# A change to a kernel

A Trainium2 kernel in raw Bass. Each change is traced through the code before it is run; then its result is given, and at the end why.

## The inputs

From the reference program:

~~~python
kernel_name = 'mk_sandwich_d1_jaxref_r4_9d0476'
~~~

The reference program's inputs, by name, type and shape:

~~~text
L0_attn_x: float32 [4, 1024, 256]
L0_attn_W_dq: float32 [64, 256]
L0_attn_W_uq: float32 [256, 64]
L0_attn_W_dkv: float32 [64, 256]
L0_attn_W_uk: float32 [256, 64]
L0_attn_W_uv: float32 [256, 64]
L0_attn_W_o: float32 [256, 256]
L0_ffn_Wg: float32 [256, 8]
L0_ffn_gamma: float32 [8, 256]
L0_ffn_beta: float32 [8, 256]
L0_ffn_W1: float32 [8, 256, 1024]
L0_ffn_b1: float32 [8, 1024]
L0_ffn_W2: float32 [8, 1024, 256]
L0_ffn_b2: float32 [8, 256]
~~~

## The kernel

This version passes the check below. Parts that the changes do not touch are left out, as marked.

~~~python
from contextlib import ExitStack
import numpy as np
import concourse.bass as bass
from concourse import mybir
F32 = mybir.dt.float32
F32R = mybir.dt.float32r
BF16 = mybir.dt.bfloat16
ALU = mybir.AluOpType
ACT = mybir.ActivationFunctionType
AX = mybir.AxisListType
P = 128
B, T, C = 4, 1024, 256
N = B * T
NH, HS, KVL = 16, 16, 64
CT = C // P
CH = 512
NCH = T // CH
TC = CH // P
TB = T // P
GH = 4
NG = NH // GH
# ... lines 22 to 25 left out
SCRATCH = "Internal"
def settle(eng, passed):
    eng.sem_inc(passed, 1)
class Store:
    def __init__(self, nc, ctx, tag):
        self.nc, self.ctx, self.tag = nc, ctx, tag
    def sb(self, name, shape, dt=F32):
        return self.ctx.enter_context(self.nc.sbuf_tensor(f"{self.tag}_{name}", shape, dt))
    def ps(self, name, shape, dt=F32):
        return self.ctx.enter_context(self.nc.psum_tensor(f"{self.tag}_{name}", shape, dt))
    def sem(self, name):
        return self.ctx.enter_context(self.nc.semaphore(f"{self.tag}_{name}"))
NSL = NG
E, F = 8, 1024
HALF_W = C * F // P
# ... lines 41 to 53 left out
def load_group(sp, d, slots, b, g):
    slot = g % NSL
# ... lines 56 to 67 left out
def project(nc, d, keep, slots):
    with ExitStack() as ctx:
# ... lines 70 to 85 left out
        rstd = s.sb("rstd", [P, 2, TC])
# ... lines 87 to 97 left out
        w_in = s.sem("w_in")
# ... lines 99 to 102 left out
        consts = s.sem("consts")
# ... lines 104 to 107 left out
        stored = [s.sem(f"stored{u}") for u in range(2)]
# ... lines 109 to 301 left out
STEPS = [(c, j, p) for c, j in BLOCKS for p in range(2)]
# ... lines 303 to 305 left out
def max_units():
    out = []
    def add(heads, pieces):
# ... lines 309 to 334 left out
def bank_jobs():
# ... lines 336 to 343 left out
    out, step, done = [[] for _ in STEPS], 0, 0
# ... lines 345 to 356 left out
def attend(nc, d, keep, slots):
    with ExitStack() as ctx:
# ... lines 359 to 368 left out
        ot = s.sb("ot", [P, CH])
        sums = s.sb("sums", [P, 2, TC, GH, VW])
# ... lines 371 to 386 stand in the diff
        bank_read = [s.sem(f"bank_read{i}") for i in range(NBK)]
        raw_in, split_hi, split_lo, split_out = (s.sem(n) for n in ("raw_in", "split_hi", "split_lo", "split_out"))
        pm_done, nh_hi, nh_done = (s.sem(n) for n in ("pm_done", "nh_hi", "nh_done"))
# ... lines 390 to 407 left out
        with nc.Block() as block:
            @block.sync
            def _(sp):
                def max_rows(g, b, n):
                    sp.wait_ge(bank_read[n % NBK], turns(b, n) + 1)
                    slot = g % NSL
                    for h in range(GH):
                        r = 64 * (h % 2) + KR
                        sp.dma_start(qg[slot][r:r + 2, h // 2, :].bitcast(F32).rearrange("k (t q) -> k t q", q=P),
                                     mt[h * 2 * TB:(h + 1) * 2 * TB, :].bitcast(F32)).then_inc(m_in[slot], 16)
# ... lines 418 to 424 left out
                def fetch_raw(expert, which):
                    if which == 0:
                        sp.dma_start(raw[:].rearrange("p (k f) -> p k f", k=CT),
                                     d["w1"][bass.ds(expert, 1)].rearrange("o (k p) f -> (o p) k f", p=P)).then_inc(raw_in, 16)
                    else:
                        sp.dma_start(raw[:].rearrange("p (k c) -> p k c", c=C),
                                     d["w2"][bass.ds(expert, 1)].rearrange("o (k p) c -> (o p) k c", p=P)).then_inc(raw_in, 16)
                def keep_split(b, g):
# ... lines 433 to 436 left out
                    sp.wait_ge(split_out, at(b, g, 32, 32))
                    if ahead(b, g, 1):
# ... lines 439 to 445 stand in the diff
                            sp.wait_ge(pv_done, at(b, g, NB, NPT))
                            load_group(sp, d, slots, b, g + 3)
# ... lines 448 to 469 stand in the diff
                    half = 1 - c
                    dst = y[:, b * NG + g + c, half * TC:(half + 1) * TC, :].rearrange("p t (h w) -> p t h w", h=GH)
# ... lines 472 to 474 left out
                    pool.tensor_tensor(dst, got[:, :, :, 0:HS], rec[:, c].unsqueeze(3).to_broadcast([P, TC, GH, HS]),
                                       ALU.mult).then_inc(y_done, 1)
                def clear(b, g, blk):
# ... lines 478 to 481 left out
                    pool.affine_select(square, square, [[0, GH], [1, P]], ALU.is_ge, 0.0, base=0,
                                       channel_multiplier=-1).then_inc(masked, 1)
                def split(b, g):
                    pool.wait_ge(raw_in, at(b, g, 16, 16))
                    for n in range(2):
                        part = slice(n * HALF_W // 2, (n + 1) * HALF_W // 2)
                        pool.tensor_copy(raw_hi[:, part], raw[:, part]).then_inc(split_hi, 1)
                    for n in range(2):
                        part = slice(n * HALF_W // 2, (n + 1) * HALF_W // 2)
# ... lines 491 to 506 left out
            def _(pe):
                pe.nop().then_inc(pv_done, NPT)
# ... lines 509 to 513 left out
                def unit(b, g, m, out):
                    heads, pieces = UNITS[m]
                    slot = g % NSL
                    if m == 0:
                        pe.wait_ge(loaded[slot], at(b, g // NSL * NSL, LOADS, NSL * LOADS + ONES))
# ... lines 519 to 544 left out
                def scores(b, g, k):
                    c, j, p = STEPS[k]
                    slot, out = g % NSL, ps_s[k % 2]
                    if k == 0:
                        pe.wait_ge(m_in[slot], at(b, g // NSL * NSL, 16, 64))
# ... lines 550 to 555 left out
                def values(b, g, blk):
                    c, j = BLOCKS[blk]
                    slot = g % NSL
                    if blk in DIAG:
                        pe.wait_ge(masked, at(b, g, len(DIAG), DIAG.index(blk) + 1))
# ... lines 561 to 588 left out
            def _(act):
                act.nop().then_inc(ex_done, 2)
                act.nop().then_inc(y_done, 2)
                def fill_mt(b, g, half, n, at_b):
                    act.wait_ge(bank_made[n % NBK], turns(at_b, n) + 1)
                    if half == 1:
                        act.nop().then_inc(bank_read[n % NBK], 1)
# ... lines 596 to 610 left out
                def body(b):
                    for g, steps in enumerate(numbered(b)[0]):
                        for k, (c, j, p) in enumerate(STEPS):
# ... lines 614 to 617 left out
                            act.activation(pt[:, blk % NPT, 2 * p:2 * p + 2, off:CH], ps_s[k % 2][:, :, off:CH],
                                           ACT.Exp, scale=HS ** -0.5).then_inc(ex_done, 1)
# ... lines 620 to 634 left out
            def _(dve):
                def unit(b, g, m, src):
                    heads, pieces = UNITS[m]
                    _, _, keys, place = pieces[0]
# ... lines 639 to 661 left out
                def job(b, g, what, n):
                    kind, more, m = what
# ... lines 664 to 683 left out
K = 2
FT = F // P
XT = 256
# ... lines 687 to 702 stand in the diff
        mv = s.sb("mv", [P, 3, TB, 2])
        veps = s.sb("veps", [P, 3, TB])
        rstd = s.sb("rstd", [P, 3, TB])
# ... lines 706 to 708 left out
        xfT = s.sb("xfT", [P, 2, CT, P])
        wg = s.sb("wg", [P, CT, E])
# ... lines 711 to 717 stand in the diff
        best = s.sb("best", [P, TB, 8])
        order = s.sb("order", [P, TB, 8], mybir.dt.uint32)
        which = s.sb("which", [P, K, TB])
        pick = s.sb("pick", [P, K, TB, E])
        taken = s.sb("taken", [P, TB, E], BF16)
        part = s.sb("part", [P, E])
        total = s.sb("total", [P, E], BF16)
        assert TILES <= 256
        efirst = s.sb("efirst", [P, E])
# ... lines 727 to 738 stand in the diff
        hit = s.sb("hit", [P, K, TB, E])
        slot_f = s.sb("slot_f", [P, K, TB])
        de = s.sb("de", [P, TILES])
# ... lines 742 to 749 left out
        ps_r = s.ps("ps_r", [P, TB, E])
        ps_n = s.ps("ps_n", [P, E])
# ... lines 752 to 757 stand in the diff
            s.sem(n) for n in ("ve_done", "yn_done", "x1_done", "xf_done", "xh_done"))
        turned, turn_kept, gated, ranked, weights_in, slots_in, gb_made = (
            s.sem(n) for n in ("turned", "turn_kept", "gated", "ranked", "weights_in", "slots_in", "gb_made"))
        exp_done, scattered, picked, owned, xf_kept, root_done = (
            s.sem(n) for n in ("exp_done", "scattered", "picked", "owned", "xf_kept", "root_done"))
        counting, counted, pad_known, padded, rows_known = (
            s.sem(n) for n in ("counting", "counted", "pad_known", "padded", "rows_known"))
        def tile(buf, b, t):
            return buf[:, bass.ds(b * TB + t, 1), :].rearrange("p o c -> p (o c)")
        def head_tile(b, t):
            return y[:, bass.ds(b * NG + 1, NG), t, :]
        def by_group(buf, t):
            return buf[:, t].rearrange("p (g w) -> p g w", g=NG)
        with nc.Block() as block:
            @block.sync
# ... lines 773 to 791 stand in the diff
                pool.memset(mhalf[:], -0.5).then_inc(consts, 1)
# ... lines 793 to 802 stand in the diff
                    settle(pool, keep["passed"])
                    pool.tensor_scalar(veps[:, n], mv[:, n, :, 1], MOE_EPS if n == 2 else LN_EPS, None, ALU.add
                                       ).then_inc(ve_done, 1)
                    pool.tensor_scalar(nmean[:, n], mv[:, n, :, 0], -1.0, None, ALU.mult).then_inc(ve_done, 1)
                    pool.wait_ge(ve_done, call * 2 + 2)
                    pool.tensor_tensor(rstd[:, n], veps[:, n], mhalf[:], ALU.pow).then_inc(root_done, 1)
                    pool.wait_ge(root_done, call + 1)
                    pool.tensor_tensor(shift[:, n], nmean[:, n], rstd[:, n], ALU.mult).then_inc(rs, 1)
                def scatter(b, first, last):
                    pool.wait_ge(slots_in, b + 1)
                    pool.wait_ge(xh_done, b + 1)
                    for n in range(first, last):
                        t, k = b * TB + n // K, n % K
                        pool.indirect_dma_start(d["xs"], bass.IndirectOffsetOnAxis(ap=slot[:, k, t:t + 1], axis=0),
                                                xh[:, t, :], None).then_inc(scattered, 16)
# ... lines 818 to 827 left out
                pool.wait_ge(scattered, 16 * K * TILES)
            @block.vector
            def _(dve):
                dve.wait_ge(consts, 3)
# ... lines 832 to 839 left out
                def residual(b):
                    dve.wait_ge(xf_in, b * 16 + 16)
                    for t in range(TB):
                        dve.wait_ge(yn_done, b * TB + t + 1)
                        dve.tensor_tensor(head_tile(b, t), tile(xf, b, t).rearrange("p (g w) -> p g w", g=NG),
                                          by_group(yn, t), ALU.add).then_inc(x1_done, 1)
                    dve.wait_ge(x1_done, b * TB + TB)
                def normalise(b, call):
                    dve.wait_ge(rs, call + 1)
                    dve.wait_ge(xf_kept, b + 1)
                    for t in range(TB):
                        dve.tensor_scalar(by_group(xb, t), head_tile(b, t), mv[:, 1, t, 0:1], rstd[:, 1, t:t + 1],
                                          ALU.subtract, ALU.mult).then_inc(xf_done, 1)
                    dve.wait_ge(xf_done, b * TB + TB)
                STEPS_B = 10
                def pick_experts(b):
                    n = 0
                    def then(ins):
                        nonlocal n
                        n += 1
                        ins.then_inc(step, 1)
                        dve.wait_ge(step, b * STEPS_B + (n + START))
# ... lines 862 to 865 left out
                    then(ins)
                    settle(dve, keep["passed"])
                    for t in range(TB):
# ... lines 869 to 874 stand in the diff
                                                which[:, k].unsqueeze(2).to_broadcast([P, TB, E]), ALU.is_equal)
                    then(ins)
                    then(dve.tensor_tensor(taken[:], pick[:, 0], pick[:, 1], ALU.add))
                    dve.nop().then_inc(picked, 1)
                    dve.wait_ge(ranked, b + 1)
                    then(dve.tensor_tensor(place[:], ps_r[:], efirst[:].unsqueeze(1).to_broadcast([P, TB, E]), ALU.add))
                    for k in range(K):
                        ins = dve.tensor_tensor(hit[:, k], pick[:, k], place[:], ALU.mult)
# ... lines 883 to 891 stand in the diff
                    dve.nop().then_inc(counting, 1)
                START = 2
# ... lines 894 to 896 left out
                def body(b):
# ... lines 898 to 900 left out
                    normalise(b, b * 3 + 1)
                    moments(2, lambda t: xb[:, t], b * 3 + 3)
# ... lines 903 to 909 stand in the diff
                with dve.Fori(1, B - 1) as b:
                    body(b)
# ... lines 912 to 916 left out
                def then(ins):
                    nonlocal n
                    n += 1
                    ins.then_inc(step, 1)
                    dve.wait_ge(step, n)
# ... lines 922 to 924 left out
                dve.nop().then_inc(pad_known, 1)
                dve.nop().then_inc(weights_in, 1)
# ... lines 927 to 931 left out
                then(dve.tensor_scalar(tiles_f[:], ps_n[:], float(XT - 1), float(XT), ALU.add, ALU.max))
                then(dve.tensor_copy(tiles_i[:], tiles_f[:]))
                then(dve.tensor_scalar(tiles_i[:], tiles_i[:], XT.bit_length() - 1, None, ALU.logical_shift_right))
                then(dve.tensor_copy(tiles_f[:], tiles_i[:]))
# ... lines 936 to 949 stand in the diff
                then(dve.tensor_reduce(edges[:], edge[:], AX.X, ALU.add))
                dve.tensor_scalar(own[:, 0], ti[:], edges[:, 0:1], None, ALU.is_ge)
                then(dve.tensor_scalar(own[:, 1], ti[:], edges[:, 1:2], None, ALU.is_lt))
                dve.tensor_tensor(own[:, 0], own[:, 0], own[:, 1], ALU.mult).then_inc(owned, 1)
# ... lines 954 to 957 left out
                dve.nop().then_inc(rows_known, 1)
# ... lines 959 to 962 left out
            def _(act):
                act.nop().then_inc(turn_kept, 2)
                act.nop().then_inc(xf_kept, 1)
# ... lines 966 to 971 left out
                def keep_batch(b, call):
                    for t in range(TB):
                        act.wait_ge(turned, b * TB + t + 1)
                        act.wait_ge(gated, b * TB + t + 1)
                        act.activation(xfT[:, t % 2], ps_x[t % 2][:], ACT.Copy).then_inc(turn_kept, 1)
# ... lines 977 to 983 stand in the diff
                    act.activation(xf[:, bass.ds(b * TB, TB), :], xb[:], ACT.Copy).then_inc(xf_kept, 1)
                norm_y(0, 0)
                with act.Fori(0, B - 1) as b:
# ... lines 987 to 989 left out
                keep_batch(B - 1, 3 * B - 1)
                act.wait_ge(weights_in, 1)
# ... lines 992 to 998 stand in the diff
                        if t < TB:
                            pe.wait_ge(xf_done, b * TB + t + 1)
# ... lines 1001 to 1018 left out
                pe.matmul(ps_n[:], ones_sq[:], total[:], start=True, stop=True).then_inc(counted, 1)
# ... lines 1020 to 1026 left out
def experts(nc, d, keep):
    with ExitStack() as ctx:
        s = Store(nc, ctx, "moe")
        ident, base, gb = keep["ident"], keep["base"], keep["gb"]
        w1 = [keep["w1_0"], [s.sb(f"w1{p}", [P, CT, F], F32R) for p in "hl"]]
# ... lines 1032 to 1038 stand in the diff
        hT = [s.sb(f"hT{p}", [P, FT, XT], F32R) for p in "hl"]
        o = s.sb("o", [P, 2, C])
        ps_x = s.ps("ps_x", [P, CT, XT])
        ps_h = [s.ps(f"ps_h{i}", [P, XT]) for i in range(4)]
        ps_o = [s.ps(f"ps_o{i}", [P, C]) for i in range(2)]
        NHB = len(ps_h)
        w_in, w_used = [keep["w_in0"], s.sem("w_in1")], s.sem("w_used")
        b_in = [s.sem(f"b_in{r}") for r in range(2)]
# ... lines 1047 to 1053 stand in the diff
                bounds = [eng.value_load(base[0:1, bass.ds(q * 2 + r, 1)], min_val=min(r, 1), max_val=NT - 1 if r == 0 else NT)
                          for r in range(3)]
                for r in range(2):
                    expert(q, r)
                    with eng.Fori(bounds[r], bounds[r + 1]) as i:
# ... lines 1059 to 1064 stand in the diff
                def tile_slots(i):
                    place = sp.value_load(keep["tile_row"][0:1, bass.ds(i, 1)], min_val=0, max_val=E * CAP // XT - 1)
                    return d["xs"][bass.ds(place * XT, XT), :].rearrange("(k p) c -> p k c", p=P)
                def fetch(slots):
                    sp.dma_start(rows[:], slots).then_inc(rows_in, 16)
# ... lines 1070 to 1114 stand in the diff
                    pe.wait_ge(xg_done, n)
                    for t in range(XT // P):
                        for k in range(CT):
# ... lines 1118 to 1120 left out
                def tile(r, i):
                    pe.wait_ge(xl_done, i + 1)
                    for f in range(FT):
                        pe.wait_ge(hf_done, i * FT + (f + 1))
                        n = 0
                        for k in range(CT):
                            for a, m in pieces:
                                ins = pe.matmul(ps_h[f % NHB][:], w1[r][a][:, k, f * P:(f + 1) * P], xT[m][:, k],
                                                start=(n == 0), stop=(n == 3 * CT - 1))
                                n += 1
                        ins.then_inc(h_made, 1)
                    turn(i + 2)
                    pe.wait_ge(o_done, i * 2 + 2)
                    for f in range(FT):
                        pe.wait_ge(hl_done, i * FT + (f + 1 + NHB))
                        for t in range(XT // P):
                            for a, m in pieces:
                                ins = pe.matmul(ps_o[t][:], hT[a][:, f, t * P:(t + 1) * P], w2[r][m][:, f],
                                                start=(f == 0 and (a, m) == pieces[0]),
                                                stop=(f == FT - 1 and (a, m) == pieces[-1]))
                    ins.then_inc(out_made, 1)
                def expert(q, r):
                    pe.wait_ge(w_in[r], q * 64 + 64)
                    settle(pe, keep["passed"])
                def leave(last):
                    pe.wait_ge(out_made, last)
                    pe.nop().then_inc(w_used, 1)
                each(pe, expert, tile, leave)
            @block.scalar
            def _(act):
                act.nop().then_inc(hf_done, NHB)
                act.nop().then_inc(xg_done, 1)
# ... lines 1153 to 1160 left out
                def tile(r, i):
                    for f in range(FT):
                        act.wait_ge(h_made, i * FT + (f + 1))
                        act.wait_ge(hl_done, i * FT + (f + 1))
                        act.activation(hf[:, f % NHB], ps_h[f % NHB][:], ACT.Relu, bias=b1[r][:, f:f + 1]).then_inc(hf_done, 1)
                    feed(bass.ds(i + 1, 1), i + 2)
                def expert(q, r):
                    act.wait_ge(b_in[r], q * 32 + 32)
                    settle(act, keep["passed"])
                each(act, expert, tile)
            @block.vector
# ... lines 1172 to 1178 stand in the diff
                feed(1)
                def tile(r, i):
                    for f in range(FT):
                        dve.wait_ge(hf_done, i * FT + (f + 1 + NHB))
                        dve.tensor_copy(hT[0][:, f], hf[:, f % NHB]).then_inc(hh_done, 1)
                        dve.wait_ge(hh_done, i * FT + (f + 1))
# ... lines 1185 to 1191 stand in the diff
                    dve.wait_ge(o_done, last * 2 + 2)
                    dve.nop().then_inc(b_used, 1)
                def expert(q, r):
                    dve.wait_ge(b_in[r], q * 32 + 32)
                    settle(dve, keep["passed"])
                each(dve, expert, tile, leave)
# ... lines 1198 to 1205 stand in the diff
        acc = s.sb("acc", [P, TILES, C])
        stats = s.sb("stats", [P, TILES, 6])
        mv = s.sb("mv", [P, TILES, 2])
        veps = s.sb("veps", [P, TILES])
        nmean = s.sb("nmean", [P, TILES])
        rstd = s.sb("rstd", [P, TILES])
        shift = s.sb("shift", [P, TILES])
        mhalf = s.sb("mhalf", [P, max(SIZES)])
        zn = s.sb("zn", [P, TILES, C])
        gathered = [s.sem(f"gathered{q}") for q in range(NQ)]
        consts, w0, w1, w2, st, ag, ve, rt, rs, zd, done, stored = (
            s.sem(n) for n in ("consts", "w0", "w1", "w2", "st", "ag", "ve", "rt", "rs", "zd", "done", "stored"))
        def part(q):
            return range(ENDS[q], ENDS[q + 1])
        with nc.Block() as block:
            @block.gpsimd
            def _(pool):
                pool.memset(mhalf[:], -0.5).then_inc(consts, 1)
                pool.wait_ge(consts, 1)
                def roots(q):
                    tiles = slice(ENDS[q], ENDS[q + 1])
                    pool.wait_ge(ag, ENDS[q + 1])
                    pool.tensor_scalar(veps[:, tiles], mv[:, tiles, 1], LN_EPS, None, ALU.add).then_inc(ve, 1)
                    pool.tensor_scalar(nmean[:, tiles], mv[:, tiles, 0], -1.0, None, ALU.mult).then_inc(ve, 1)
                    pool.wait_ge(ve, q * 2 + 2)
# ... lines 1231 to 1245 stand in the diff
                    act.activation(acc[:, t], xf[:, t], ACT.Identity, scale=wgt[:, 2, t:t + 1]).then_inc(w0, 1)
                for q in range(NQ):
                    act.wait_ge(rs, q + 1)
                    for t in part(q):
                        act.activation(zn[:, t], acc[:, t], ACT.Identity, scale=rstd[:, t:t + 1], bias=shift[:, t:t + 1]
# ... lines 1251 to 1264 stand in the diff
                                                 ).then_inc(w1, 1)
                    for t in part(q):
                        dve.wait_ge(w1, t + 1)
                        dve.scalar_tensor_tensor(acc[:, t], g[:, t, 1], wgt[:, 1, t:t + 1], acc[:, t], ALU.mult, ALU.add
                                                 ).then_inc(w2, 1)
                    for t in part(q):
                        dve.wait_ge(w2, t + 1)
                        dve.bn_stats(stats[:, t], acc[:, t]).then_inc(st, 1)
# ... lines 1273 to 1291 stand in the diff
        keep = {"ident": s.sb("ident", [P, P]), "passed": s.sem("passed"),
                "identb": s.sb("identb", [P, P], BF16), "future": s.sb("future", [P, P], BF16)}
        keep["y"] = s.sb("y", [P, B * NG + 1, TB, GH * HS])
        with ExitStack() as inner:
            slots = {part: [] for part in ("q", "k", "v", "loaded", "init")}
            add_slot(slots, Store(nc, inner, "slots"), 0)
            project(nc, d, keep, slots)
# ... lines 1299 to 1306 stand in the diff
        with ExitStack() as inner:
            w = Store(nc, inner, "weights")
            keep["w_in0"] = w.sem("in0")
# ... lines 1310 to 1314 left out
def kernel(**inputs):
# ... lines 1316 to 1320 left out
    arrays = {
# ... lines 1322 to 1324 left out
        "ident": np.eye(P, dtype=np.float32),
        "identb": np.eye(P).astype(ml_dtypes.bfloat16), "future": future.astype(ml_dtypes.bfloat16),
        "wg": w["Wg"], "before": np.triu(np.ones((P, P)), 1).astype(ml_dtypes.bfloat16),
# ... lines 1328 to 1333 stand in the diff
    nc = bacc.Bacc("TRN2", target_bir_lowering=False, num_devices=1)
    d = {}
    for name in _INS:
        arrays[name] = np.ascontiguousarray(arrays[name])
        d[name] = nc.dram_tensor(f"in_{name}", arrays[name].shape, mybir.dt.from_np(arrays[name].dtype),
                                 kind="ExternalInput").ap()
    d["qs"] = nc.dram_tensor("qs", (B, 2, NH * HS, T), F32, kind=SCRATCH).ap()
    d["ks"] = nc.dram_tensor("ks", (B, 2, NH * HS, T), F32, kind=SCRATCH).ap()
# ... lines 1342 to 1349 stand in the diff
    return r.results[0]["out_0"].reshape(B, T, C)
~~~

## The check

Each version is built for the chip and then run in the instruction-level simulator with its race detector on. The run must end, and the outputs must be finite and agree with the reference within bounds. A version can fail by a data race, a semaphore race, a deadlock, NaN or inf, wrong values, a read of memory that it has not written, or a refusal by the build. The simulator fills memory that was never written with NaN and refuses most reads of bytes that still belong to an earlier tile.

## Change 1, to the kernel above

~~~diff
--- before.py
+++ after.py
@@ -371,16 +371,13 @@
         rec = s.sb("rec", [P, 2, TC, GH])
         minus = s.sb("minus", [P, TC, GH])
         onesb = s.sb("onesb", [1, CH], BF16)
-        zeros = s.sb("zeros", [P, C])
         raw = s.sb("raw", [P, HALF_W])
         raw_hi = s.sb("raw_hi", [P, HALF_W], F32R)
-        blank_rows = NT * XT // (B * NG)
-        assert blank_rows % P == 0
         ps_s = [s.ps(f"ps_s{i}", [P, 2, CH]) for i in range(2)]
         ps_m = [s.ps(f"ps_m{i}", [P, CH]) for i in range(NBK)]
         ps_o = s.ps("ps_o", [P, CH])
         m_in = [s.sem(f"m_in{g}") for g in range(NSL)]
-        started, masked, blank = s.sem("started"), s.sem("masked"), s.sem("blank")
+        started, masked = s.sem("started"), s.sem("masked")
         st_made, ex_done, pv_done, ot_done, rec_done, y_done = (
             s.sem(n) for n in ("st_made", "ex_done", "pv_done", "ot_done", "rec_done", "y_done"))
         bank_made = [s.sem(f"bank_made{i}") for i in range(NBK)]
@@ -439,7 +436,6 @@
                         fetch_raw(b * (NG // 2) + (g + 1) // 2, (g + 1) % 2)
                 fetch_raw(0, 0)
                 max_rows(0, 0, first.index(("turn", 0, 0)))
-                sp.wait_ge(started, 2)
                 def body(b):
                     for g, steps in enumerate(numbered(b)[0]):
                         if ahead(b, g, 3):
@@ -448,22 +444,17 @@
                         if ahead(b, g, 1):
                             max_rows(g + 1, b, turn_job(steps))
                         keep_split(b, g)
-                        sp.dma_start(d["ys"][bass.ds(b * (NG * blank_rows) + g * blank_rows, blank_rows), :]
-                                     .rearrange("(p k) c -> p k c", p=P),
-                                     zeros[:].unsqueeze(1).to_broadcast([P, blank_rows // P, C])).then_inc(blank, 16)
                 with sp.Fori(0, B - 1) as b:
                     body(b)
                 body(B - 1)
-                sp.wait_ge(blank, 16 * B * NG)
             @block.gpsimd
             def _(pool):
                 pool.memset(onesb[:], 1.0).then_inc(started, 1)
-                pool.memset(zeros[:], 0.0).then_inc(started, 1)
                 pool.memset(minus[:], -1.0).then_inc(started, 1)
                 for g in range(1, NSL):
                     pool.memset(qg[g][:].bitcast(F32), 0.0).then_inc(slots["init"][g], 1)
                     pool.memset(kg[g][:].bitcast(F32), 0.0).then_inc(slots["init"][g], 1)
-                pool.wait_ge(started, 3)
+                pool.wait_ge(started, 2)
                 def divide(b, g, c, n):
                     pool.wait_ge(bank_read[n % NBK], turns(b, n) + 1)
                     pool.wait_ge(y_done, at(b, g, 2, c + 1))
@@ -687,16 +678,19 @@
 NT = K * N // XT + E
 CAP = N + XT
 MOE_EPS = 1e-6
+ROW = C + 2
 TILES = N // P
 def route(nc, d, keep):
     with ExitStack() as ctx:
         s = Store(nc, ctx, "route")
         ident = keep["ident"]
         y, xf = keep["y"], keep["xf"]
-        wgt, slot, base = keep["wgt"], keep["slot"], keep["base"]
+        wgt, base = keep["wgt"], keep["base"]
+        slot = s.sb("slot", [P, K, TILES], mybir.dt.uint32)
         gb = keep["gb"]
         w1, w2 = keep["w1_0"], keep["w2_0"]
-        xh = s.sb("xh", [P, TILES, C])
+        xh = s.sb("xh", [P, TILES, ROW])
+        home = s.sb("home", [P, TILES + XT // P])
         yn = s.sb("yn", [P, TB, C])
         xb = s.sb("xb", [P, TB, C])
         stats = s.sb("stats", [P, 3, TB, 6])
@@ -711,7 +705,7 @@
         before = s.sb("before", [P, P], BF16)
         ones = s.sb("ones", [P, TILES])
         ones_sq = s.sb("ones_sq", [P, P], BF16)
-        ei = s.sb("ei", [P, E])
+        ei = keep["ei"]
         ti = s.sb("ti", [E, NT + 2])
         gam = s.sb("gam", [E, 2, C])
         etile = s.sb("etile", [E, 1])
@@ -727,12 +721,7 @@
         place = s.sb("place", [P, TB, E])
         pad_f = s.sb("pad_f", [P, E])
         pad = s.sb("pad", [P, E], mybir.dt.int32)
-        zeros = s.sb("zeros", [P, C])
-        pick_all = s.sb("pick_all", [P, K, TILES, E])
-        slot_all = s.sb("slot_all", [P, K, TILES])
-        hit_all = s.sb("hit_all", [P, K, TILES, E])
-        moved = s.sb("moved", [P, K, TILES])
-        apart = s.sb("apart", [P, E])
+        zeros = s.sb("zeros", [P, XT // P, ROW])
         tiles_i = s.sb("tiles_i", [P, E], mybir.dt.int32)
         tiles_f = s.sb("tiles_f", [P, E])
         base_f = s.sb("base_f", [P, E + 1])
@@ -752,6 +741,7 @@
         ps_t = s.ps("ps_t", [1, NT + 2])
         ps_b = s.ps("ps_b", [P, 2, CT, NT + 2])
         c_in, consts = s.sem("c_in"), s.sem("consts")
+        homes = s.sem("homes")
         xf_in = s.sem("xf_in")
         stat, aggr, rs, step = s.sem("stat"), s.sem("aggr"), s.sem("rs"), s.sem("step")
         ve_done, yn_done, x1_done, xf_done, xh_done = (
@@ -773,19 +763,24 @@
             def _(sp):
                 for dst, src in ((wg[:], d["wg"].rearrange("(k p) e -> p k e", p=P)), (before[:], d["before"]),
                                  (ei[:], d["ei"]), (ti[:], d["ti"]), (gam[:, 0], d["gamma"]), (gam[:, 1], d["beta"]),
-                                 (etile[:], d["etile"])):
+                                 (etile[:], d["etile"]), (home[:], d["home"])):
                     sp.dma_start(dst, src).then_inc(c_in, 16)
                 for b in range(B):
                     sp.dma_start(xf[:, b * TB:(b + 1) * TB], d["x"][b * T:(b + 1) * T, :].rearrange("(k p) c -> p k c", p=P)
                                  ).then_inc(xf_in, 16)
                     sp.wait_ge(xf_in, b * 16 + 16)
+                for which, w in enumerate((w1, w2)):
+                    for part in range(2):
+                        sp.dma_start(w[part][:].bitcast(F32).rearrange("p k f -> p (k f)"), d["ws"][0, which, part]
+                                     ).then_inc(keep["w_in0"], 16)
                 sp.wait_ge(consts, 4)
+                sp.wait_ge(homes, 2)
                 sp.wait_ge(pad_known, 1)
                 settle(sp, keep["passed"])
                 for e in range(E):
                     row = sp.value_load(pad[0:1, e:e + 1], min_val=e * CAP, max_val=e * CAP + N)
                     sp.dma_start(d["xs"][bass.ds(row, XT), :].rearrange("(k p) c -> p k c", p=P),
-                                 zeros[:].unsqueeze(1).to_broadcast([P, XT // P, C])).then_inc(padded, 16)
+                                 zeros[:]).then_inc(padded, 16)
                 sp.wait_ge(padded, 16 * E)
             @block.gpsimd
             def _(pool):
@@ -793,10 +788,6 @@
                 pool.memset(ones[:], 1.0).then_inc(consts, 1)
                 pool.memset(ones_sq[:], 1.0).then_inc(consts, 1)
                 pool.memset(zeros[:], 0.0).then_inc(consts, 1)
-                for which, w in enumerate((w1, w2)):
-                    for part in range(2):
-                        pool.dma_start(w[part][:].bitcast(F32).rearrange("p k f -> p (k f)"), d["ws"][0, which, part]
-                                       ).then_inc(keep["w_in0"], 16)
                 pool.wait_ge(consts, 4)
                 def roots(n, call):
                     pool.wait_ge(aggr, call * TB + TB)
@@ -869,6 +860,7 @@
                         ins = dve.max_index(order[:, t], best[:, t], ps_g[:, t])
                     then(ins)
                     dve.tensor_tensor(de[:, bass.ds(b * TB, TB)], best[:, :, 1], best[:, :, 0], ALU.subtract)
+                    dve.tensor_copy(xh[:, bass.ds(b * TB, TB), C + 1], order[:, :, 1])
                     then(dve.tensor_copy(which[:], order[:, :, 0:K].rearrange("p t k -> p k t")))
                     for k in range(K):
                         ins = dve.tensor_tensor(pick[:, k], ei[:].unsqueeze(1).to_broadcast([P, TB, E]),
@@ -883,9 +875,6 @@
                     then(ins)
                     then(dve.tensor_reduce(slot_f[:], hit[:], AX.X, ALU.add))
                     dve.tensor_copy(slot[:, :, bass.ds(b * TB, TB)], slot_f[:]).then_inc(slots_in, 1)
-                    dve.tensor_copy(slot_all[:, :, bass.ds(b * TB, TB)], slot_f[:])
-                    for k in range(K):
-                        dve.tensor_copy(pick_all[:, k, bass.ds(b * TB, TB), :], pick[:, k])
                     then(dve.tensor_reduce(part[:], taken[:].rearrange("p t e -> p e t"), AX.X, ALU.add))
                     then(dve.tensor_tensor(total[:], total[:], part[:], ALU.add))
                     assert n == STEPS_B
@@ -903,7 +892,10 @@
                     residual(b + 1)
                     moments(1, lambda t: head_tile(b + 1, t), b * 3 + 4)
                 body(0)
-                dve.wait_ge(c_in, 16 * 7)
+                dve.wait_ge(c_in, 16 * 8)
+                dve.tensor_copy(xh[:, :, C], home[:, 0:TILES]).then_inc(homes, 1)
+                dve.wait_ge(consts, 4)
+                dve.tensor_copy(zeros[:, :, C], home[:, TILES:]).then_inc(homes, 1)
                 dve.memset(total[:], 0.0).then_inc(step, 1)
                 dve.tensor_scalar(efirst[:], ei[:], float(CAP), None, ALU.mult).then_inc(step, 1)
                 dve.wait_ge(step, START)
@@ -936,14 +928,6 @@
                 then(dve.memset(base_f[:, 0:1], 0.0))
                 then(dve.tensor_tensor_scan(base_f[:, 1:E + 1], ones[:, 0:E], tiles_f[:], 0.0, ALU.mult, ALU.add))
                 then(dve.tensor_copy(base[:], base_f[:]))
-                then(dve.scalar_tensor_tensor(apart[:], base_f[:, 0:E], float(XT), efirst[:], ALU.mult, ALU.subtract))
-                for k in range(K):
-                    ins = dve.tensor_tensor(hit_all[:, k], pick_all[:, k], apart[:].unsqueeze(1).to_broadcast([P, TILES, E]),
-                                            ALU.mult)
-                then(ins)
-                then(dve.tensor_reduce(moved[:], hit_all[:], AX.X, ALU.add))
-                then(dve.tensor_tensor(moved[:], moved[:], slot_all[:], ALU.add))
-                then(dve.tensor_copy(keep["out_slot"][:], moved[:]))
                 for k in range(2):
                     ins = dve.tensor_tensor(edge[:, k], ident[0:E, 0:E], base_f[0:E, k:k + E], ALU.mult)
                 then(ins)
@@ -977,7 +961,7 @@
                     act.wait_ge(rs, call + 1)
                     settle(act, keep["passed"])
                     for t in range(TB):
-                        ins = act.activation(tile(xh, b, t), xb[:, t], ACT.Identity, scale=rstd[:, 2, t:t + 1],
+                        ins = act.activation(tile(xh, b, t)[:, 0:C], xb[:, t], ACT.Identity, scale=rstd[:, 2, t:t + 1],
                                              bias=shift[:, 2, t:t + 1])
                     ins.then_inc(xh_done, 1)
                     act.wait_ge(xh_done, b + 1)
@@ -992,7 +976,7 @@
                 act.activation(wgt[:, 1], de[:], ACT.Exp).then_inc(exp_done, 1)
             @block.tensor
             def _(pe):
-                pe.wait_ge(c_in, 16 * 7)
+                pe.wait_ge(c_in, 16 * 8)
                 pe.nop().then_inc(gated, 2)
                 with pe.Fori(0, B) as b:
                     for t in range(TB + 1):
@@ -1032,7 +1016,11 @@
         w2 = [keep["w2_0"], [s.sb(f"w2{p}", [P, FT, C], F32R) for p in "hl"]]
         b1 = [s.sb(f"b1{r}", [P, FT]) for r in range(2)]
         b2 = [s.sb(f"b2{r}", [P, C]) for r in range(2)]
-        rows = s.sb("rows", [P, 2, C])
+        rows = s.sb("rows", [P, 2, ROW])
+        tag = s.sb("tag", [P, 2, 2])
+        chosen = s.sb("chosen", [P, 2])
+        place = s.sb("place", [P, 2])
+        home = s.sb("home", [P, 2], mybir.dt.uint32)
         xg = s.sb("xg", [P, CT, XT])
         xT = [s.sb(f"xT{p}", [P, CT, XT], F32R) for p in "hl"]
         hf = s.sb("hf", [P, 4, XT])
@@ -1047,7 +1035,7 @@
         rows_in, turned, xg_done, xh_done, xl_done, h_made, hf_done, hh_done, hl_done, up_done, out_made, o_done, stored = (
             s.sem(n) for n in ("rows_in", "turned", "xg_done", "xh_done", "xl_done", "h_made", "hf_done", "hh_done", "hl_done",
                                "up_done", "out_made", "o_done", "stored"))
-        b_used = s.sem("b_used")
+        b_used, tagged, homed, o_free = s.sem("b_used"), s.sem("tagged"), s.sem("homed"), s.sem("o_free")
         pieces = ((0, 0), (0, 1), (1, 0))
         def each(eng, expert, tile, late=None):
             with eng.Fori(0, E // 2) as q:
@@ -1059,6 +1047,19 @@
                         tile(r, i)
                     if late:
                         late(bounds[r + 1])
+        def each_expert(eng, expert, tile, late):
+            for q in range(E // 2):
+                bounds = [eng.value_load(base[0:1, q * 2 + r:q * 2 + r + 1], min_val=q * 2 + r, max_val=NT - E + q * 2 + r)
+                          for r in range(3)]
+                for r in range(2):
+                    expert(q, r)
+                    with eng.Fori(bounds[r], bounds[r + 1]) as i:
+                        if late:
+                            tile(r, i)
+                        else:
+                            tile(q, r, i)
+                    if late:
+                        late(q, r)
         with nc.Block() as block:
             @block.sync
             def _(sp):
@@ -1070,45 +1071,68 @@
                 fetch(d["xs"][0:XT, :].rearrange("(k p) c -> p k c", p=P))
                 second = tile_slots(1)
                 sp.wait_ge(turned, 1)
+                sp.wait_ge(tagged, 1)
                 fetch(second)
-                sp.nop().then_inc(stored, 1)
+                def biases(q, r):
+                    sp.dma_start(b1[r][:], d["b1"][:, bass.ds(q * 2 + r, 1), :].rearrange("p o f -> p (o f)")
+                                 ).then_inc(b_in[r], 16)
+                    sp.dma_start(b2[r][:], d["b2"][bass.ds(q * 2 + r, 1), :].rearrange("o c -> (o c)").partition_broadcast(P)
+                                 ).then_inc(b_in[r], 16)
+                def fill(q, r):
+                    for which, w in enumerate((w1[r], w2[r])):
+                        for part in range(2):
+                            sp.dma_start(w[part][:].bitcast(F32).rearrange("p k f -> p (k f)"),
+                                         d["ws"][bass.ds(q * 2 + r, 1), which, part].rearrange("o p f -> (o p) f")
+                                         ).then_inc(w_in[r], 16)
+                    biases(q, r)
+                biases(0, 0)
+                fill(0, 1)
                 def tile(r, i):
                     ahead = tile_slots(i + 2)
                     sp.wait_ge(turned, i + 2)
+                    sp.wait_ge(tagged, i + 2)
                     fetch(ahead)
-                    sp.wait_ge(o_done, i * 2 + 4)
-                    sp.dma_start(d["ys"][bass.ds(i * XT, XT), :].rearrange("(k p) c -> p k c", p=P), o[:]
-                                 ).then_inc(stored, 16)
-                each(sp, lambda q, r: None, tile)
+                def leave(q, r):
+                    if q + 1 < E // 2:
+                        sp.wait_ge(w_used, q * 2 + r + 1)
+                        sp.wait_ge(b_used, q * 2 + r + 1)
+                        fill(q + 1, r)
+                each_expert(sp, lambda q, r: None, tile, leave)
                 total = sp.value_load(base[0:1, E:E + 1], min_val=1, max_val=NT)
-                sp.wait_ge(stored, total * 16 + 1)
-                settle(sp, keep["passed"])
                 sp.wait_ge(rows_in, total * 16 + 32)
                 settle(sp, keep["passed"])
             @block.gpsimd
             def _(pool):
-                def biases(q, r):
-                    pool.dma_start(b1[r][:], d["b1"][:, bass.ds(q * 2 + r, 1), :].rearrange("p o f -> p (o f)")
-                                   ).then_inc(b_in[r], 16)
-                    pool.dma_start(b2[r][:], d["b2"][bass.ds(q * 2 + r, 1), :].rearrange("o c -> (o c)").partition_broadcast(P)
-                                   ).then_inc(b_in[r], 16)
-                def fill(q, r):
-                    pool.wait_ge(w_used, q * 2 + r + 1)
-                    pool.wait_ge(b_used, q * 2 + r + 1)
-                    for which, w in enumerate((w1[r], w2[r])):
-                        for part in range(2):
-                            pool.dma_start(w[part][:].bitcast(F32).rearrange("p k f -> p (k f)"),
-                                           d["ws"][bass.ds(q * 2 + r, 1), which, part].rearrange("o p f -> (o p) f")
-                                           ).then_inc(w_in[r], 16)
-                    biases(q, r)
-                biases(0, 0)
-                fill(0, 1)
-                with pool.Fori(1, E // 2) as q:
-                    for r in range(2):
-                        fill(q, r)
+                def read_tag(n):
+                    pool.wait_ge(rows_in, n * 16)
+                    settle(pool, keep["passed"])
+                    pool.tensor_copy(tag[:], rows[:, :, C:ROW]).then_inc(tagged, 1)
+                read_tag(1)
+                def tile(q, r, i):
+                    pool.wait_ge(tagged, i + 1)
+                    settle(pool, keep["passed"])
+                    pool.tensor_scalar(chosen[:], tag[:, :, 1], keep["ei"][:, q * 2 + r:q * 2 + r + 1], None, ALU.is_equal
+                                       ).then_inc(homed, 1)
+                    pool.wait_ge(homed, i * 3 + 1)
+                    settle(pool, keep["passed"])
+                    pool.tensor_tensor(place[:], chosen[:], tag[:, :, 0], ALU.add).then_inc(homed, 1)
+                    pool.wait_ge(homed, i * 3 + 2)
+                    settle(pool, keep["passed"])
+                    pool.tensor_copy(home[:], place[:]).then_inc(homed, 1)
+                    pool.wait_ge(homed, i * 3 + 3)
+                    settle(pool, keep["passed"])
+                    read_tag(i + 2)
+                    pool.wait_ge(o_done, i * 2 + 4)
+                    settle(pool, keep["passed"])
+                    for t in range(XT // P):
+                        pool.indirect_dma_start(d["ys"], bass.IndirectOffsetOnAxis(ap=home[:, t:t + 1], axis=0),
+                                                o[:, t], None).then_inc(stored, 16)
+                    pool.wait_ge(stored, i * 32 + 32)
+                    settle(pool, keep["passed"])
+                    pool.nop().then_inc(o_free, 1)
+                each_expert(pool, lambda q, r: None, tile, None)
             @block.tensor
             def _(pe):
-                pe.nop().then_inc(w_used, 2)
                 pe.nop().then_inc(up_done, 1)
                 def turn(n):
                     pe.wait_ge(rows_in, n * 16)
@@ -1172,7 +1196,7 @@
             def _(dve):
                 dve.nop().then_inc(hl_done, NHB)
                 dve.nop().then_inc(o_done, 2)
-                dve.nop().then_inc(b_used, 2)
+                dve.nop().then_inc(o_free, 1)
                 def feed(n):
                     dve.wait_ge(xh_done, n)
                     dve.tensor_tensor(xT[1][:], xg[:], xT[0][:], ALU.subtract).then_inc(xl_done, 1)
@@ -1185,7 +1209,7 @@
                         dve.tensor_tensor(hT[1][:, f], hf[:, f % NHB], hT[0][:, f], ALU.subtract).then_inc(hl_done, 1)
                     feed(i + 2)
                     dve.wait_ge(out_made, i + 1)
-                    dve.wait_ge(stored, i * 16 + 1)
+                    dve.wait_ge(o_free, i + 1)
                     for t in range(XT // P):
                         dve.tensor_tensor(o[:, t], ps_o[t][:], b2[r][:], ALU.add).then_inc(o_done, 1)
                 def leave(last):
@@ -1198,8 +1222,8 @@
 def combine(nc, d, keep):
     with ExitStack() as ctx:
         s = Store(nc, ctx, "comb")
-        y, xf, wgt, slot = keep["y"], keep["xf"], keep["wgt"], keep["out_slot"]
-        SIZES = (8, 8, 6, 6, 4)
+        y, xf, wgt = keep["y"], keep["xf"], keep["wgt"]
+        SIZES = (4, 8, 8, 8, 4)
         NQ, ENDS = len(SIZES), [sum(SIZES[:q]) for q in range(len(SIZES) + 1)]
         assert ENDS[-1] == TILES
         g = s.sb("g", [P, TILES, K, C])
@@ -1231,15 +1255,17 @@
                     pool.tensor_tensor(rstd[:, tiles], veps[:, tiles], mhalf[:, 0:SIZES[q]], ALU.pow).then_inc(rt, 1)
                     pool.wait_ge(rt, q + 1)
                     pool.tensor_tensor(shift[:, tiles], nmean[:, tiles], rstd[:, tiles], ALU.mult).then_inc(rs, 1)
+                def attention(q):
+                    for t in part(q):
+                        pool.wait_ge(zd, t + 1)
+                        z = zn[:, t].rearrange("p (g w) -> p g w", g=NG)
+                        b = t // TB
+                        pool.tensor_tensor(z, z, y[:, b * NG + 1:(b + 1) * NG + 1, t % TB, :], ALU.add).then_inc(done, 1)
                 for q in range(NQ):
-                    for t in part(q):
-                        for k in range(K):
-                            pool.indirect_dma_start(g[:, t, k], None, d["ys"],
-                                                    bass.IndirectOffsetOnAxis(ap=slot[:, k, t:t + 1], axis=0)
-                                                    ).then_inc(gathered[q], 16)
+                    roots(q)
                     if q > 0:
-                        roots(q - 1)
-                roots(NQ - 1)
+                        attention(q - 1)
+                attention(NQ - 1)
             @block.scalar
             def _(act):
                 for t in range(TILES):
@@ -1251,14 +1277,8 @@
                                        ).then_inc(zd, 1)
             @block.vector
             def _(dve):
-                def attention(q):
-                    for t in part(q):
-                        dve.wait_ge(zd, t + 1)
-                        z = zn[:, t].rearrange("p (g w) -> p g w", g=NG)
-                        b = t // TB
-                        dve.tensor_tensor(z, z, y[:, b * NG + 1:(b + 1) * NG + 1, t % TB, :], ALU.add).then_inc(done, 1)
                 for q in range(NQ):
-                    dve.wait_ge(gathered[q], 16 * K * SIZES[q])
+                    dve.wait_ge(gathered[q], 16)
                     for t in part(q):
                         dve.wait_ge(w0, t + 1)
                         dve.scalar_tensor_tensor(acc[:, t], g[:, t, 0], wgt[:, 0, t:t + 1], acc[:, t], ALU.mult, ALU.add
@@ -1273,19 +1293,19 @@
                     for t in part(q):
                         dve.wait_ge(st, t + 1)
                         dve.bn_aggr(mv[:, t], stats[:, t]).then_inc(ag, 1)
-                    if q > 1:
-                        attention(q - 2)
-                for q in range(NQ - 2, NQ):
-                    attention(q)
             @block.sync
             def _(sp):
+                for q in range(NQ):
+                    sp.dma_start(g[:, ENDS[q]:ENDS[q + 1]].rearrange("p t k c -> p t (k c)"),
+                                 d["ys"][ENDS[q] * P * K:ENDS[q + 1] * P * K, :].rearrange("(t p k) c -> p t (k c)", p=P, k=K)
+                                 ).then_inc(gathered[q], 16)
                 for q in range(NQ):
                     sp.wait_ge(done, ENDS[q + 1])
                     sp.dma_start(d["out"][ENDS[q] * P:ENDS[q + 1] * P, :].rearrange("(k p) c -> p k c", p=P),
                                  zn[:, ENDS[q]:ENDS[q + 1]]).then_inc(stored, 16)
                 sp.wait_ge(stored, 16 * NQ)
 _INS = ["x", "wz", "wdq", "wuqT", "wuq", "wuk", "wuv", "woT", "ident", "identb", "future",
-        "wg", "before", "ei", "ti", "etile", "gamma", "beta", "w1", "w2", "b1", "b2"]
+        "wg", "before", "ei", "ti", "etile", "home", "gamma", "beta", "w1", "w2", "b1", "b2"]
 def build(nc, d):
     with ExitStack() as ctx:
         s = Store(nc, ctx, "keep")
@@ -1299,8 +1319,7 @@
             attend(nc, d, keep, slots)
         keep["xf"] = s.sb("xf", [P, TILES, C])
         keep["wgt"] = s.sb("wgt", [P, 3, TILES])
-        keep["slot"] = s.sb("slot", [P, K, TILES], mybir.dt.uint32)
-        keep["out_slot"] = s.sb("out_slot", [P, K, TILES], mybir.dt.uint32)
+        keep["ei"] = s.sb("ei", [P, E])
         keep["base"] = s.sb("base", [P, E + 1], mybir.dt.int32)
         keep["tile_row"] = s.sb("tile_row", [1, NT + 2], mybir.dt.int32)
         keep["gb"] = s.sb("gb", [P, 2, CT, NT + 2])
@@ -1328,6 +1347,8 @@
         "ei": np.tile(np.arange(E, dtype=np.float32), (P, 1)),
         "ti": np.tile(np.arange(NT + 2, dtype=np.float32), (E, 1)),
         "etile": (np.arange(E, dtype=np.float32) * (CAP // XT)).reshape(E, 1),
+        "home": np.concatenate([K * np.arange(N).reshape(TILES, P).T, K * (N + np.arange(XT)).reshape(XT // P, P).T],
+                               axis=1).astype(np.float32),
         "gamma": w["gamma"], "beta": w["beta"], "w1": w["W1"], "w2": w["W2"],
         "b1": w["b1"].reshape(E, FT, P).transpose(2, 0, 1), "b2": w["b2"],
     }
@@ -1342,8 +1363,8 @@
     d["vs"] = nc.dram_tensor("vs", (B * NG, P, TB, GH * VW), F32, kind=SCRATCH).ap()
     d["ws"] = nc.dram_tensor("ws", (E, 2, 2, P, HALF_W), F32, kind=SCRATCH).ap()
     d["rows01"] = nc.dram_tensor("rows01", (2, 2, 2, T), F32, kind=SCRATCH).ap()
-    d["xs"] = nc.dram_tensor("xs", (E * CAP, C), F32, kind=SCRATCH).ap()
-    d["ys"] = nc.dram_tensor("ys", (NT * XT, C), F32, kind=SCRATCH).ap()
+    d["xs"] = nc.dram_tensor("xs", (E * CAP, ROW), F32, kind=SCRATCH).ap()
+    d["ys"] = nc.dram_tensor("ys", (K * (N + XT), C), F32, kind=SCRATCH).ap()
     d["out"] = nc.dram_tensor("out_0", (N, C), F32, kind="ExternalOutput").ap()
     build(nc, d)
     r = run_bass_kernel_spmd(nc, [{f"in_{name}": arrays[name] for name in _INS}], core_ids=[0])
~~~

### Trace

1. Hunks in order.
- attend: `zeros`, `blank_rows`, `blank`, the blanking DMA of `ys` and `sp.wait_ge(started, 2)` go; Pool waits `started` 2 instead of 3.
- route buffers: `ROW = 258`; `slot` local; `xh` [P,32,258]; new `home` [P,34]; `ei` from `keep`; `zeros` [P,2,258]; the `*_all`, `moved`, `apart` tiles go; new semaphore `homes`.
- route SP: eighth `c_in` load; the `w_in0` loads move from Pool; waits on `homes`.
- route DVE: writes `xh` columns C+1 and C, `zeros` column C; `c_in` 128; `out_slot` code goes.
- route ACT writes `xh[..., 0:C]`; PE waits `c_in` 128.
- experts: `rows` [P,2,258]; `tag`, `chosen`, `place`, `home`; `tagged`, `homed`, `o_free`; `each_expert`; weight loads move to SP; Pool scatters `o` into `ys`; seeds of `w_used`, `b_used` go.
- combine: new `SIZES`; `attention` moves to Pool; plain SP loads of `g`.
- host: `home` input; `xs` (E·CAP, 258); `ys` (8704, 256).

2. `started`. Pool now increments twice (`onesb`, `minus`) and waits for 2, which is consistent. The removed SP wait guarded only the `zeros` read. Is there another waiter? The PE and DVE preambles of attend are left out. Before the change `onesb` was count 1 and `minus` count 3; the only printed waits are the two in the diff.

3. `ys` without blanking. `home[p,t] = 2·(t·128+p)`; the destination row is `home + chosen`. Token n writes row 2n in its first expert (`chosen` 0, since that expert differs from `order[:, :, 1]`) and 2n+1 in its second. Rows 0..8191 are each written once. Combine reads rows `ENDS[q]*P*K` up to 32·128·2 = 8192 in order (t p k), matching `g[:, t, k]` with `wgt[:, k]`. Pad rows carry `home` = 2·(4096+j), j < 256, plus `chosen` = 1 for expert 0 (column C+1 is zero): at most 8703, below 8704. Every row combine loads is written under the name `ys`.

4. Repeated indices in one scatter. A 128-row DMA holds distinct tokens and pad rows of distinct j, since the pad DMA writes 256 consecutive rows with distinct j. The Trainium skill, DMA: Bandwidth & Descriptors, requires unique destination indices within one indirect DMA, and that holds. Pad destinations repeat across tiles, but `pool.wait_ge(stored, i * 32 + 32)` completes tile i before tile i+1 issues. The two DMAs of one tile cover disjoint tokens and disjoint j.

5. `xh` column C+1. DVE copies `order[:, :, 1]` with no increment of its own. `order` was written before `then(ins)`, so the read is ordered. The reader is Pool's `scatter(b)`, behind `pool.wait_ge(slots_in, b + 1)`. `slots_in` rides on a later DVE instruction of the same `pick_experts(b)`, after several `then` waits on `step`. The Trainium skill, PSUM — Partial Sum Buffer, gives the VectorE queue as strict FIFO and says engine-attached increments fire on completion. The neighbouring `de` write is carried the same way through `step`. The next `max_index` into `order` follows those waits too. ACT writes columns 0:256 only, disjoint bytes.

6. `xh` column C. Written once for all 32 tiles after `dve.wait_ge(c_in, 16 * 8)`, the full count of eight loads. Pool never waits on `homes`. Is the scatter ordered after the write? The copy precedes the `memset(total)` and `efirst` instructions, whose `step` increments DVE awaits with `dve.wait_ge(step, START)`. `pick_experts` needs `efirst`, so `slots_in` 1 comes later on the same FIFO. The chain holds through `slots_in`.

7. `zeros`. Pool's memset is the fourth `consts` increment; DVE waits `consts` 4 before writing column C; SP waits `consts` 4 and `homes` 2 before the pad DMAs. Shapes: `zeros[:, :, C]` [P,2], `home[:, 32:]` [P,2]. All 258 columns are written before the read.

8. `w_in0` from SP. Four DMAs give 64; both sides are F32 through `bitcast`, so no cast arises on HWDGE. Expert slot 0: q=0 waits 64, and `fill(1, 0)` adds 64 for the wait at 128. `ws` was written in the earlier block.

9. `w_used`, `b_used` without seeds. PE and DVE increment once per expert in `leave`. SP `leave(0,0)` waits for 1, then refills slot 0 with expert 2; `leave(0,1)` waits for 2; `leave(2,1)` waits for 6 and loads expert 7; q=3 loads nothing. `b_in[r]` gains 32 per expert, matching `q * 32 + 32`. ACT's read of `b1[r]` precedes `hf_done`, which DVE awaits before `o_done` and `b_used`. `fill(0, 1)` writes fresh buffers. The full-count waits are unambiguous: the next fill needs `w_used`, which follows the waits.

10. Deadlock at an expert boundary? Let the last tile of expert 0 be i. SP fetches rows i+2 after `turned` i+2 and `tagged` i+2, then blocks in `leave`. PE's tile i holds `turn(i + 2)`, which needs `rows_in` (i+2)·16, fetched in SP's tile i−1 (fetch count 2+i). Pool's `read_tag(i + 2)` in tile i needs the same count. PE's second matmul needs `o_done` 2i+2 from tile i−1. DVE needs `o_free` i+1: seed 1 plus Pool tiles 0..i−1. None depends on the blocked SP.

11. Pool tile loop by hand. `read_tag(1)` waits `rows_in` 16, copies tile 0's tag, `tagged` 1. Tile 0: waits `tagged` 1, `homed` 1, 2, 3, then `read_tag(2)` overwrites `tag` after both reads have completed. SP's second fetch waits `tagged` 1 and `turned` 1; fetch n+1 waits `tagged` n, so one fetch is in flight and `rows_in` n·16 is exact. Tile i waits `o_done` 2i+4 (seed 2), scatters, waits `stored`, then the `nop` raises `o_free` after that wait, so `o` and `home` are free. Last tile total−1: `read_tag(total + 1)` needs (total+1)·16, and SP issues total+2 fetches. That look-ahead tag is copied but unused; the `tile_row` values for i ≥ total come from left-out lines.

12. Bounds in `each_expert`. `base[e]` lies in [e, 40−8+e], because `ALU.max` with XT gives every expert a tile and the total is at most 40; e = 8 gives [8, 40]. `i + 2` ≤ 41 fits `tile_row` of 42. The unrolled loads use 12 values per engine; the Trainium skill does not say how many registers exist.

13. Operand legality. Pool touches only SBUF. `is_equal` with an fp32 pointer scalar, fp32 add and a cast to uint32 below 8704 are exact. The Trainium skill, GPSIMD Engine Reference, warns that consecutive Pool instructions are unordered across cores; each pair here has a `homed` wait. The lines reading `rows` in `turn` are left out.

14. Combine. Each `gathered[q]` has one DMA, waited at 16. Pool order: roots(0), roots(1), attention(0), and so on; attention(q−1) needs `zd` from ACT, which needs `rs` q, already raised. DVE waits on neither. `mhalf` is 8 wide. SIZES sum to 32. Route gains about 1.5 KiB and drops several tiles; experts gains under 100 bytes.

15. Weighing. No printed line yields a fault. The riskiest new accesses are the scatter's read of `xh` columns C and C+1, closed by `pool.wait_ge(slots_in, b + 1)`, and the reuse of `o`, closed by `dve.wait_ge(o_free, i + 1)`. Residual risk lies in the left-out lines and in a builder refusal of the new Pool operations. The version should pass.

Verdict before the run: it passes the check (chance of passing: 62 in 100).

### Result

The version passed the check. It also gave the right result on a Trainium2 chip.

## Why change 1 passed

A near version failed with a data race:

~~~text
RaceCondition: Single-core race (core 0)
WRITE(ys) without proper synchronization with prior op WRITE(ys) that updates moe_stored to 144, but this WRITE only waited on moe_stored >= 128. Both are SDMA packets (numbered per (queue, engine) ring, over the whole run, in the order their producers registered them): prior is packet #80 on SWDGE queue 0 (qPoolDynamic) engine 10; current is packet #81 on SWDGE queue 0 (qPoolDynamic) engine 10: same ring (engine 10), but no packet from #80 up to (not including) #81 carries DMB or WB, and a bit on the later packet itself orders nothing before it. Remedy: DMB or WB on the earlier packet (or one [cut]
[cut]
~~~

From that version to this one:

~~~diff
--- before.py
+++ after.py
@@ -691,5 +691,5 @@
         w1, w2 = keep["w1_0"], keep["w2_0"]
         xh = s.sb("xh", [P, TILES, ROW])
-        home = s.sb("home", [P, TILES + 1])
+        home = s.sb("home", [P, TILES + XT // P])
         yn = s.sb("yn", [P, TB, C])
         xb = s.sb("xb", [P, TB, C])
@@ -722,5 +722,5 @@
         pad_f = s.sb("pad_f", [P, E])
         pad = s.sb("pad", [P, E], mybir.dt.int32)
-        zeros = s.sb("zeros", [P, ROW])
+        zeros = s.sb("zeros", [P, XT // P, ROW])
         tiles_i = s.sb("tiles_i", [P, E], mybir.dt.int32)
         tiles_f = s.sb("tiles_f", [P, E])
@@ -781,5 +781,5 @@
                     row = sp.value_load(pad[0:1, e:e + 1], min_val=e * CAP, max_val=e * CAP + N)
                     sp.dma_start(d["xs"][bass.ds(row, XT), :].rearrange("(k p) c -> p k c", p=P),
-                                 zeros[:].unsqueeze(1).to_broadcast([P, XT // P, ROW])).then_inc(padded, 16)
+                                 zeros[:]).then_inc(padded, 16)
                 sp.wait_ge(padded, 16 * E)
             @block.gpsimd
@@ -896,5 +896,5 @@
                 dve.tensor_copy(xh[:, :, C], home[:, 0:TILES]).then_inc(homes, 1)
                 dve.wait_ge(consts, 4)
-                dve.tensor_copy(zeros[:, C:C + 1], home[:, TILES:TILES + 1]).then_inc(homes, 1)
+                dve.tensor_copy(zeros[:, :, C], home[:, TILES:]).then_inc(homes, 1)
                 dve.memset(total[:], 0.0).then_inc(step, 1)
                 dve.tensor_scalar(efirst[:], ei[:], float(CAP), None, ALU.mult).then_inc(step, 1)
@@ -1348,5 +1348,5 @@
         "ti": np.tile(np.arange(NT + 2, dtype=np.float32), (E, 1)),
         "etile": (np.arange(E, dtype=np.float32) * (CAP // XT)).reshape(E, 1),
-        "home": np.concatenate([K * np.arange(N).reshape(TILES, P).T, K * (N + np.arange(P)).reshape(P, 1)],
+        "home": np.concatenate([K * np.arange(N).reshape(TILES, P).T, K * (N + np.arange(XT)).reshape(XT // P, P).T],
                                axis=1).astype(np.float32),
         "gamma": w["gamma"], "beta": w["beta"], "w1": w["W1"], "w2": w["W2"],
@@ -1365,5 +1365,5 @@
     d["rows01"] = nc.dram_tensor("rows01", (2, 2, 2, T), F32, kind=SCRATCH).ap()
     d["xs"] = nc.dram_tensor("xs", (E * CAP, ROW), F32, kind=SCRATCH).ap()
-    d["ys"] = nc.dram_tensor("ys", (K * (N + P), C), F32, kind=SCRATCH).ap()
+    d["ys"] = nc.dram_tensor("ys", (K * (N + XT), C), F32, kind=SCRATCH).ap()
     d["out"] = nc.dram_tensor("out_0", (N, C), F32, kind="ExternalOutput").ap()
     build(nc, d)
~~~

The weakest place is Pool's scatter loop, `for t in range(XT // P): pool.indirect_dma_start(d["ys"], ...)`. Its two DMAs have no wait between them, and `pool.wait_ge(stored, i * 32 + 32)` orders only tile against tile. The rule, from the message: two DMA writes on one ring with no wait between them are not ordered, so these two must write disjoint rows.

Tokens do, at 2n or 2n+1. Pad rows do because `K * (N + np.arange(XT))` gives 256 distinct homes, `dve.tensor_copy(zeros[:, :, C], home[:, TILES:])` puts them in both halves of `zeros`, and `ys` has `K * (N + XT)` = 8704 rows for a largest index of 8703.

The near version broadcast one `zeros` row set over both halves with `K * (N + np.arange(P))`, so pad rows j and j+128 shared a home. A tile with more than 128 pad rows then writes one `ys` row from both DMAs. The counts fit tile 4: 128 = 3·32+32 is tile 3's wait, and 144 is the `t` = 0 DMA. The later write is the `t` = 1 DMA, the only other write of `ys` issued before the wait for 160; the message names no row. Those rows lie at 8192 and above, which combine never loads, so harm on a chip from the near version is doubtful (not run).

The trace in hindsight. Step 4 decided it: "The two DMAs of one tile cover disjoint tokens and disjoint j". Step 15 ranked `xh` and `o` as riskiest and omitted this scatter, where the near version broke.

Step 13 is false in "each pair here has a `homed` wait": the `tag` copy and its reader `chosen` are ordered by `pool.wait_ge(tagged, i + 1)`. The pair is still ordered.

Steps 2, 8 (`ws`), 11 (`tile_row` past the last tile) and 13 (`turn`) rested on left-out lines, as did step 4's placement of `pad`. The pass settles these for the check's inputs, and the doubts on registers (step 12) and on a builder refusal.

To carry over. When several scatter DMAs into one DRAM tensor are issued with no wait between them, check that their destination indices are disjoint across the DMAs as well as within each, padding rows included.
